# Graph attention layer with adjacency-masked heads, layer norm and residual

A Trainium2 kernel in raw Bass, and a series of changes to it. Each change is traced through the code, then its result is given.

The kernel handles 128 graphs in 32 steps of four, as a software pipeline: step t projects group t, attends for group t - 1, finishes group t - 2 and normalises group t + 1. The tensor, scalar, vector and gpsimd queues each walk their own fixed `ORDER` of tokens and the sync queue runs a fixed step without one, all with two steps peeled in front, a `Fori` over pairs of steps, and four peeled behind. The scalar queue turns `h_hi` and `h_lo` into `hT` by DMA transpose, the sync queue builds `stack` from `pairs` and `crow`, the tensor queue forms scores, values and projections in PSUM, and the scalar, vector and gpsimd queues do the elementwise work. Buffers such as `x_sb`, `y_sb`, `hT`, `v_sb` and `stack` are doubled by step parity. Ordering between queues comes from explicit semaphores, most with thresholds counted per step, for example 32 on `hT_in` for each pair of transposes.

## The inputs

The reference program's inputs, by name, type and shape:

~~~text
x: float32 [128, 128, 256]
adj: float32 [128, 128]
L0_gnn_b: float32 [128]
L1_gnn_w_qkv: float32 [256, 768]
L1_gnn_w_proj: float32 [256, 256]
L1_gnn_b_proj: float32 [256]
L1_gnn_ln_gamma: float32 [256]
L1_gnn_ln_beta: float32 [256]
~~~

## The kernel

This version passes the check below.

~~~python
from contextlib import ExitStack
import numpy as np
import concourse.bass as bass
from concourse import mybir
B, N, D = 128, 128, 256
H, HD = 8, 32
G = 4
STEPS = B // G
P = 128
DC = D // P
HC = P // HD
UNITS = G * DC
STACK = 3 * HD
ROWS = STACK + 2
WS = 16.0
MS = 32.0
MASKED = -1e30
SCALE = float(HD) ** -0.5 / (WS * WS)
EPS = 1e-5
SC_SLOTS = 3
SUM_SEL = 2.0 ** -8
ROW_SEL = 2.0 ** -8
OS = WS * ROW_SEL / SUM_SEL
P_SLOTS = 4
PAIRS = 4 * DC * G * N
DMAS = 3 * HC
ACT_CONST = 4
DVE_CONST = 14 + 2 * HC
def build(nc, x, adj, bias0, w_qkv, w_proj, b_proj, gamma, beta, out):
    F32, F16, BF16 = mybir.dt.float32, mybir.dt.float16, mybir.dt.bfloat16
    ALU, ACT, AX = mybir.AluOpType, mybir.ActivationFunctionType, mybir.AxisListType
    with ExitStack() as ctx:
        def sb(name, shape, dt=F32):
            return ctx.enter_context(nc.sbuf_tensor(name, shape, dt))
        def ps(name, shape, dt=F32):
            return ctx.enter_context(nc.psum_tensor(name, shape, dt))
        def sem(name):
            return ctx.enter_context(nc.semaphore(name))
        adj_sb = sb("adj_sb", [P, N])
        w_sb = sb("w_sb", [P, DC, 3 * D])
        wp_sb = sb("wp_sb", [P, DC, D])
        gamma_sb = sb("gamma_sb", [P, D])
        beta_sb = sb("beta_sb", [P, D])
        bproj_sb = sb("bproj_sb", [P, D])
        bproj_r1 = sb("bproj_r1", [P, D])
        bproj_r2 = sb("bproj_r2", [P, D])
        bias0_sb = sb("bias0_sb", [P, 1])
        w_hi = sb("w_hi", [P, DC, 3 * D], F16)
        w_lo = sb("w_lo", [P, DC, 3 * D], F16)
        adjT_hi = sb("adjT_hi", [P, N], F16)
        adjT_lo = sb("adjT_lo", [P, N], F16)
        mask_q = sb("mask_q", [P, HC, N], BF16)
        mask_k = sb("mask_k", [P, HC, N], BF16)
        bp_parts = sb("bp_parts", [P, 3, D], F16)
        bp_rows = sb("bp_rows", [P, D], F16)
        bias_ones = sb("bias_ones", [P, P], F16)
        identf = sb("identf", [P, P])
        ident16 = sb("ident16", [P, P], F16)
        identb = sb("identb", [P, P], BF16)
        sel_sum = sb("sel_sum", [P, UNITS, HD])
        sel_row = sb("sel_row", [P, UNITS, HC, HD], F16)
        lo_pick = sb("lo_pick", [P, HC, UNITS])
        lo_rows = sb("lo_rows", [P, 1])
        wp_hi = sb("wp_hi", [P, DC, D], F16)
        wp_lo = sb("wp_lo", [P, DC, D], F16)
        mhalf = sb("mhalf", [P, G])
        dve_cell = sb("dve_cell", [P, 2])
        pool_cell = sb("pool_cell", [P, 4])
        act_cell = sb("act_cell", [P, 1])
        x_sb = sb("x_sb", [P, 2, G, D])
        y_sb = sb("y_sb", [P, 2, G, D])
        st1 = sb("st1", [P, G, 6])
        mv1 = sb("mv1", [P, G, 2])
        negm1 = sb("negm1", [P, G])
        ve1 = sb("ve1", [P, G])
        rstd1 = sb("rstd1", [P, G])
        z_sb = sb("z_sb", [P, G, D])
        h_hi = sb("h_hi", [P, G, D], F16)
        h_lo = sb("h_lo", [P, G, D], F16)
        hT = sb("hT", [P, 2, 2, G, DC, N], F16)
        amax = sb("amax", [P, G])
        l0 = sb("l0", [P, 2, G])
        v_sb = sb("v_sb", [P, 2, G, D])
        pairs = sb("pairs", [P, 2, DC, 2, G * N], F16)
        stack = sb("stack", [P, 2, 2, H, G, N], F16)
        smax = sb("smax", [P, H, G])
        crow = sb("crow", [H * G, 2, N], F16)
        p_sb = sb("p_sb", [P, P_SLOTS, HC, N])
        pv_sb = sb("pv_sb", [P, G, DC, N])
        rsum = sb("rsum", [P, N])
        rsum16 = sb("rsum16", [P, N], F16)
        rpair = sb("rpair", [P, N], F16)
        oT = sb("oT", [P, G, DC, N])
        oT_hi = sb("oT_hi", [P, G, DC, N], F16)
        oT_lo = sb("oT_lo", [P, G, DC, N], F16)
        o_sb = sb("o_sb", [P, G, D])
        st2 = sb("st2", [P, G, 6])
        mv2 = sb("mv2", [P, G, 2])
        ve2 = sb("ve2", [P, G])
        rstd2 = sb("rstd2", [P, G])
        t_sb = sb("t_sb", [P, G, D])
        sc_ps = [ps(f"sc_ps{i}", [P, HC, N]) for i in range(SC_SLOTS)]
        a_ps = [ps(f"a_ps{i}", [P, G * N]) for i in range(2)]
        sum_ps = ps("sum_ps", [P, 4, N])
        pv_ps = ps("pv_ps", [P, 2 * DC, N])
        o_ps = ps("o_ps", [P, 2, D])
        core_load = sem("core_load")
        c_load = sem("c_load")
        pool_const = sem("pool_const")
        act_const = sem("act_const")
        dve_const = sem("dve_const")
        adjT_ps = sem("adjT_ps")
        x_loaded = sem("x_loaded")
        stats1 = sem("stats1")
        mv1_ready = sem("mv1_ready")
        norm1 = sem("norm1")
        z_ready = sem("z_ready")
        hhi_ready = sem("hhi_ready")
        hlo_ready = sem("hlo_ready")
        hT_in = sem("hT_in")
        a_psum = sem("a_psum")
        amax_ready = sem("amax_ready")
        l0_ready = sem("l0_ready")
        v_psum = sem("v_psum")
        v_ready = sem("v_ready")
        qk_psum = sem("qk_psum")
        qkhi_ready = sem("qkhi_ready")
        qklo_ready = sem("qklo_ready")
        stacked = [sem(f"stacked{j}") for j in range(DC)]
        s_psum = sem("s_psum")
        smax_ready = sem("smax_ready")
        maxT_psum = sem("maxT_psum")
        chi_ready = sem("chi_ready")
        clo_ready = sem("clo_ready")
        crow_in = sem("crow_in")
        st_psum = sem("st_psum")
        p_ready = sem("p_ready")
        pv_psum = sem("pv_psum")
        pv_ready = sem("pv_ready")
        rsum_ready = sem("rsum_ready")
        rsum16_ready = sem("rsum16_ready")
        rpair_ready = sem("rpair_ready")
        r_psum = sem("r_psum")
        oT_ready = sem("oT_ready")
        ohi_ready = sem("ohi_ready")
        olo_ready = sem("olo_ready")
        o_psum = sem("o_psum")
        o_ready = sem("o_ready")
        stats2 = sem("stats2")
        mv2_ready = sem("mv2_ready")
        norm2 = sem("norm2")
        y_init = sem("y_init")
        y_beta = sem("y_beta")
        y_o = sem("y_o")
        tg_ready = sem("tg_ready")
        y_ready = sem("y_ready")
        stored = sem("stored")
        pool_zero = sem("pool_zero")
        ms_rows = sem("ms_rows")
        xg = x.rearrange("(g b) n d -> g n b d", b=G)
        og = out.rearrange("(g b) n d -> g n b d", b=G)
        def wait(eng, s, value):
            if not isinstance(value, int) or value > 0:
                eng.wait_ge(s, value)
        def pipeline(eng, step):
            step(0, 0, True, False, False, True)
            step(1, 1, True, True, False, True)
            with eng.Fori(2, STEPS - 2, 2) as t:
                step(t, 0, True, True, True, True)
                step(t + 1, 1, True, True, True, True)
            step(STEPS - 2, 0, True, True, True, True)
            step(STEPS - 1, 1, True, True, True, False)
            step(STEPS, 0, False, True, True, False)
            step(STEPS + 1, 1, False, False, True, False)
        block = ctx.enter_context(nc.Block())
        @block.sync
        def _(sp):
            nc.sync.dma_start(x_sb[:, 0], xg[0]).then_inc(x_loaded, 16)
            nc.sync.dma_start(adj_sb[:], adj).then_inc(core_load, 16)
            nc.sync.dma_start(w_sb[:], w_qkv.rearrange("(c p) n -> p c n", p=P)).then_inc(core_load, 16)
            nc.sync.dma_start(wp_sb[:], w_proj.rearrange("(c p) n -> p c n", p=P)).then_inc(c_load, 16)
            nc.sync.dma_start(bias0_sb[:], bias0.rearrange("(p o) -> p o", o=1)).then_inc(c_load, 16)
            for vec, dst in ((gamma, gamma_sb), (beta, beta_sb), (b_proj, bproj_sb)):
                nc.sync.dma_start(dst[:], vec.rearrange("(o d) -> o d", o=1).to_broadcast([P, D])).then_inc(c_load, 16)
            def step(t, par, a, bc, d, prep):
                if bc:
                    for part, done in enumerate((chi_ready, clo_ready)):
                        sp.wait_ge(done, t)
                        row = stack[STACK + part:STACK + part + 1, 1 - par, 0].rearrange("p h b n -> p (h b) n")
                        nc.sync.dma_start(row, crow[:, part]).then_inc(crow_in, 16)
                if a:
                    for j in range(DC):
                        if j == 0:
                            wait(sp, st_psum, UNITS * (t - 1))
                        both = sp.snap(4 * t + 2 * j + 2) if not isinstance(t, int) else 4 * t + 2 * j + 2
                        wait(sp, qkhi_ready, both)
                        wait(sp, qklo_ready, both)
                        for i in range(HC):
                            head = slice(HD * i, HD * (i + 1))
                            high = bass.AP(pairs[:].tensor, HD * i * PAIRS + 2 * j * G * N,
                                           [[PAIRS, HD], [(2 * DC + 1) * G * N, 2], [1, G * N]])
                            for blk, src in enumerate((high, pairs[head, 0, j], pairs[head, 1, j])):
                                dst = stack[blk * HD:(blk + 1) * HD, par, :, HC * j + i]
                                nc.sync.dma_start(dst.rearrange("p s b n -> p s (b n)"), src).then_inc(stacked[j], 16)
            pipeline(sp, step)
        @block.tensor
        def _(pe):
            pe.wait_ge(core_load, 16 * 2)
            pe.wait_ge(pool_const, 1)
            nc.tensor.transpose(sc_ps[0][:, 0, :], adj_sb[:], identf[:]).then_inc(adjT_ps, 1)
            pe.wait_ge(pool_const, 3)
            pe.wait_ge(act_const, 2)
            pe.wait_ge(dve_const, 3)
            def layer0(t, i):
                pe.wait_ge(qkhi_ready, 4 * t + i + 1)
                pe.wait_ge(qklo_ready, 4 * t + i + 1)
                for k, (w, h) in enumerate(((adjT_hi, h_hi), (adjT_hi, h_lo), (adjT_lo, h_hi))):
                    mm = nc.tensor.matmul(a_ps[i][:], w[:], h[:, 2 * i:2 * i + 2].rearrange("p b d -> p (b d)"),
                                          start=(k == 0), stop=(k == 2))
                mm.then_inc(a_psum, 1)
            def project_qk(t, par, c):
                if c == 0:
                    pe.wait_ge(hT_in, 32 * (t + 1))
                if c < 2:
                    wait(pe, v_ready, 2 * t - 1 + c)
                else:
                    pe.wait_ge(amax_ready, 2 * t + c - 1)
                col = (c % 2) * D + (c // 2) * P
                k = 0
                for w, part in ((w_hi, 0), (w_hi, 1), (w_lo, 0)):
                    for dc in range(DC):
                        mm = nc.tensor.matmul(a_ps[c % 2][:].rearrange("p (b n) -> p b n", b=G), w[:, dc, col:col + P],
                                              hT[:, par, part, :, dc],
                                              start=(k == 0), stop=(k == 5))
                        k += 1
                mm.then_inc(qk_psum, 1)
            def project_v(t, par, i):
                pe.wait_ge(qkhi_ready, 4 * t + 3 + i)
                pe.wait_ge(qklo_ready, 4 * t + 3 + i)
                for bb in range(2):
                    k = 0
                    for part, w in ((0, w_hi), (1, w_hi), (0, w_lo)):
                        for dc in range(DC):
                            mm = nc.tensor.matmul(a_ps[i][:, bb * D:(bb + 1) * D], hT[:, par, part, 2 * i + bb, dc],
                                                  w[:, dc, 2 * D:3 * D], start=(k == 0), stop=(k == 5))
                            k += 1
                mm.then_inc(v_psum, 1)
            def scores(g, par, u):
                j, b = u // G, u % G
                if b == 0:
                    pe.wait_ge(stacked[j], 16 * DMAS * (g + 1))
                if u < SC_SLOTS:
                    wait(pe, p_ready, UNITS * (g - 1) + (8, 6, 7)[u])
                else:
                    pe.wait_ge(smax_ready, UNITS * g + u - SC_SLOTS + 1)
                to = sc_ps[u % SC_SLOTS]
                nc.tensor.matmul(to[:].rearrange("p h n -> p (h n)"), identb[:],
                                 mask_q[:].rearrange("p h n -> p (h n)"), start=True, stop=False, skip_group_check=True)
                for i in range(HC):
                    h = HC * j + i
                    mm = nc.tensor.matmul(to[:, i], stack[0:STACK, par, 0, h, b], stack[0:STACK, par, 1, h, b],
                                          start=False, stop=True, skip_group_check=True)
                mm.then_inc(s_psum, 1)
            def transpose_max(g):
                pe.wait_ge(smax_ready, UNITS * (g + 1))
                wait(pe, rsum_ready, g)
                nc.tensor.transpose(sum_ps[0:H * G, 1, :], smax[:].rearrange("p h b -> p (h b)"),
                                    identf[:]).then_inc(maxT_psum, 1)
            def scores_T(g, par, u):
                b, j = u // DC, u % DC
                if u == 0:
                    pe.wait_ge(crow_in, 32 * (g + 1))
                if u < SC_SLOTS:
                    pe.wait_ge(smax_ready, UNITS * g + 6 + u)
                else:
                    pe.wait_ge(p_ready, UNITS * g + u - SC_SLOTS + 1)
                to = sc_ps[(UNITS + u) % SC_SLOTS]
                nc.tensor.matmul(to[:].rearrange("p h n -> p (h n)"), identb[:],
                                 mask_k[:].rearrange("p h n -> p (h n)"), start=True, stop=False, skip_group_check=True)
                for i in range(HC):
                    h = HC * j + i
                    mm = nc.tensor.matmul(to[:, i], stack[0:ROWS, par, 1, h, b], stack[0:ROWS, par, 0, h, b],
                                          start=False, stop=True, skip_group_check=True)
                mm.then_inc(st_psum, 1)
            def values(g, par, u):
                b, j = u // DC, u % DC
                pe.wait_ge(p_ready, UNITS * g + u + 1)
                if j == 0:
                    if b % 2 == 0:
                        pe.wait_ge(v_ready, 2 * g + b // 2 + 1)
                    wait(pe, pv_ready, G * g + b)
                if u == 0:
                    wait(pe, oT_ready, G * g)
                    wait(pe, rsum_ready, g)
                    pe.wait_ge(clo_ready, g + 1)
                for i in range(HC):
                    h = HC * j + i
                    nc.tensor.matmul(pv_ps[HD * i:HD * (i + 1), j], v_sb[:, par, b, HD * h:HD * (h + 1)],
                                     p_sb[:, u % P_SLOTS, i], start=True, stop=True)
                for i in range(HC):
                    mm = nc.tensor.matmul(sum_ps[HD * i:HD * (i + 1), 0], sel_sum[:, u], p_sb[:, u % P_SLOTS, i],
                                          start=(u == 0), stop=(u == UNITS - 1), skip_group_check=True)
                mm.then_inc(pv_psum, 1)
            def spread(g, b):
                if b == 0:
                    pe.wait_ge(rpair_ready, g + 1)
                    pe.wait_ge(pv_ready, G * (g + 1))
                else:
                    pe.wait_ge(oT_ready, G * g + b)
                for j in range(DC):
                    mm = nc.tensor.matmul(pv_ps[:, j], sel_row[:, b * DC + j].rearrange("p h d -> p (h d)"), rpair[:],
                                          start=True, stop=True)
                mm.then_inc(r_psum, 1)
            def project_o(g, b):
                pe.wait_ge(ohi_ready, G * g + b + 1)
                pe.wait_ge(olo_ready, G * g + b + 1)
                wait(pe, o_ready, G * g + b)
                nc.tensor.matmul(o_ps[:, 0], bias_ones[:], bp_rows[:], start=True, stop=False)
                for k, (o, w) in enumerate(((oT_hi, wp_hi), (oT_hi, wp_lo), (oT_lo, wp_hi))):
                    for j in range(DC):
                        mm = nc.tensor.matmul(o_ps[:, 0], o[:, b, j], w[:, j], start=False, stop=(k == 2 and j == DC - 1))
                mm.then_inc(o_psum, 1)
            ORDER = ("S0 S1 S2 R0 S3 R1 S4 S5 R2 O0 S6 O1 R3 S7 Q0 O2 M0 Q1 O3 "
                     "L0 L1 E0 E1 E2 Q2 P0 P1 Q3 E3 P2 E4 P3 E5 V0 E6 P4 V1 P5 E7 P6 P7").split()
            def step(t, par, a, bc, d, prep):
                if isinstance(t, int) and t == 1:
                    pe.wait_ge(pool_const, 7)
                    pe.wait_ge(act_const, ACT_CONST)
                    pe.wait_ge(dve_const, DVE_CONST)
                    pe.wait_ge(ms_rows, 2)
                for what in ORDER:
                    kind, i = what[0], int(what[1])
                    if kind == "L" and a:
                        layer0(t, i)
                    elif kind == "Q" and a:
                        project_qk(t, par, i)
                    elif kind == "V" and a:
                        project_v(t, par, i)
                    elif kind == "S" and bc:
                        scores(t - 1, 1 - par, i)
                    elif kind == "M" and bc:
                        transpose_max(t - 1)
                    elif kind == "E" and bc:
                        scores_T(t - 1, 1 - par, i)
                    elif kind == "P" and bc:
                        values(t - 1, 1 - par, i)
                    elif kind == "R" and d:
                        spread(t - 2, i)
                    elif kind == "O" and d:
                        project_o(t - 2, i)
            pipeline(pe, step)
        @block.scalar
        def _(act):
            act.wait_ge(pool_zero, 4)
            act.wait_ge(adjT_ps, 1)
            nc.scalar.activation(adjT_hi[:], sc_ps[0][:, 0, :], ACT.Copy, scale=WS).then_inc(act_const, 1)
            act.wait_ge(core_load, 16 * 2)
            nc.scalar.activation(w_hi[:], w_sb[:], ACT.Copy, scale=WS).then_inc(act_const, 1)
            def later_constants():
                act.wait_ge(c_load, 16 * 5)
                nc.scalar.activation(wp_hi[:], wp_sb[:], ACT.Copy, scale=WS).then_inc(act_const, 1)
                nc.scalar.activation(bp_parts[:, 0], bproj_sb[:], ACT.Copy).then_inc(act_const, 1)
            def h_high(t, b):
                act.wait_ge(z_ready, G * t + b + 1)
                if b == 0:
                    wait(act, a_psum, 2 * t)
                    wait(act, hT_in, 32 * t)
                nc.scalar.activation(h_hi[:, b], z_sb[:, b], ACT.Relu).then_inc(hhi_ready, 1)
            def transpose_h(t, par):
                wait(act, v_psum, 2 * (t - 1))
                act.wait_ge(hhi_ready, G * (t + 1))
                act.wait_ge(hlo_ready, G * (t + 1))
                nc.scalar.activation(act_cell[:], pool_cell[:, 0:1], ACT.Copy)
                for part, h in enumerate((h_hi, h_lo)):
                    nc.scalar.dma_start_transpose(hT[:, par, part].rearrange("p b c n -> p (b c) n"),
                                                  h[:].rearrange("p b d -> p (b d)")).then_inc(hT_in, 16)
            def layer0_numbers(t, par):
                act.wait_ge(amax_ready, 2 * (t + 1))
                nc.scalar.activation(l0[:, par], amax[:], ACT.Relu, bias=bias0_sb[:, 0:1],
                                     scale=1.0 / WS).then_inc(l0_ready, 1)
            def start_y(g, par, b):
                if b == 0:
                    act.wait_ge(l0_ready, g + 1)
                    wait(act, stored, 16 * (g - 1))
                nc.scalar.activation(y_sb[:, par, b], x_sb[:, par, b], ACT.Identity,
                                     bias=l0[:, par, b:b + 1]).then_inc(y_init, 1)
            def load_x(t, par):
                wait(act, y_init, G * (t - 1))
                nc.scalar.dma_start(x_sb[:, par], xg[t]).then_inc(x_loaded, 16)
            def take_v(t, par, i):
                act.wait_ge(v_psum, 2 * t + i + 1)
                nc.scalar.activation(v_sb[:, par, 2 * i:2 * i + 2].rearrange("p b d -> p (b d)"), a_ps[i][:],
                                     ACT.Copy).then_inc(v_ready, 1)
            def qk_high(t, c):
                act.wait_ge(qk_psum, 4 * t + c + 1)
                if c % 2 == 0:
                    wait(act, stacked[c // 2], 16 * DMAS * t)
                nc.scalar.activation(pairs[:, c % 2, c // 2, c % 2], a_ps[c % 2][:], ACT.Copy).then_inc(qkhi_ready, 1)
            def max_high(g):
                act.wait_ge(maxT_psum, g + 1)
                wait(act, crow_in, 32 * g)
                nc.scalar.activation(crow[:, 0], sum_ps[0:H * G, 1, :], ACT.Copy, scale=-1.0 / MS).then_inc(chi_ready, 1)
            def exps(g, u):
                act.wait_ge(st_psum, UNITS * g + u + 1)
                wait(act, pv_psum, UNITS * g + u - P_SLOTS + 1)
                nc.scalar.activation(p_sb[:, u % P_SLOTS], sc_ps[(UNITS + u) % SC_SLOTS][:], ACT.Exp,
                                     scale=SCALE).then_inc(p_ready, 1)
            def take_pv(g, b):
                act.wait_ge(pv_psum, UNITS * g + DC * (b + 1))
                if b == 0:
                    wait(act, oT_ready, G * g)
                nc.scalar.activation(pv_sb[:, b], pv_ps[:, 0:DC], ACT.Copy).then_inc(pv_ready, 1)
            def o_high(g, b):
                act.wait_ge(oT_ready, G * g + b + 1)
                if b == 0:
                    wait(act, o_psum, G * g)
                nc.scalar.activation(oT_hi[:, b], oT[:, b], ACT.Copy).then_inc(ohi_ready, 1)
            def take_o(g, b):
                act.wait_ge(o_psum, G * g + b + 1)
                if b == 0:
                    wait(act, y_o, G * g)
                    wait(act, tg_ready, G * g)
                nc.scalar.activation(o_sb[:, b], o_ps[:, 0], ACT.Copy, scale=1.0 / (OS * WS)).then_inc(o_ready, 1)
            ORDER = ("T3 C0 C1 O0 C2 O1 Y0 C3 Q0 O2 M0 Y1 Q1 Y2 Y3 X0 E0 L0 "
                     "E1 E2 Q2 A0 O3 Q3 E3 H0 E4 A1 H1 H2 E5 E6 V0 A2 H3 E7 A3 V1 W0").split()
            def step(t, par, a, bc, d, prep):
                for what in ORDER:
                    kind, i = what[0], int(what[1])
                    if kind == "Y" and bc:
                        start_y(t - 1, 1 - par, i)
                    elif kind == "T" and isinstance(t, int) and t == 0:
                        later_constants()
                        load_x(1, 1)
                    elif kind == "L" and a:
                        layer0_numbers(t, par)
                    elif kind == "Q" and a:
                        qk_high(t, i)
                    elif kind == "V" and a:
                        take_v(t, par, i)
                    elif kind == "M" and bc:
                        max_high(t - 1)
                    elif kind == "E" and bc:
                        exps(t - 1, i)
                    elif kind == "A" and bc:
                        take_pv(t - 1, i)
                    elif kind == "O" and d:
                        take_o(t - 2, i)
                    elif kind == "C" and d:
                        o_high(t - 2, i)
                    elif kind == "X" and prep and not (isinstance(t, int) and t == 0):
                        load_x(t + 1, 1 - par)
                    elif kind == "H" and prep:
                        h_high(t + 1, i)
                    elif kind == "W" and prep:
                        transpose_h(t + 1, 1 - par)
            for b in range(G):
                h_high(0, b)
            transpose_h(0, 0)
            pipeline(act, step)
        @block.vector
        def _(dve):
            nc.vector.memset(mhalf[:], -0.5).then_inc(dve_const, 1)
            def stats_x(t, par):
                dve.wait_ge(x_loaded, 16 * (t + 1))
                wait(dve, mv1_ready, G * t)
                for b in range(G):
                    nc.vector.bn_stats(st1[:, b], x_sb[:, par, b]).then_inc(stats1, 1)
            def aggregate_x(t):
                dve.wait_ge(stats1, G * (t + 1))
                wait(dve, norm1, 3 * t)
                nc.vector.memset(dve_cell[:, 0:1], 0.0)
                for b in range(G):
                    nc.vector.bn_aggr(mv1[:, b], st1[:, b]).then_inc(mv1_ready, 1)
            def h_low(t, b):
                dve.wait_ge(hhi_ready, G * t + b + 1)
                if b == 0:
                    wait(dve, a_psum, 2 * t)
                nc.vector.scalar_tensor_tensor(h_lo[:, b], z_sb[:, b], 0.0, h_hi[:, b], ALU.max,
                                               ALU.subtract).then_inc(hlo_ready, 1)
            def layer0_max(t, i):
                dve.wait_ge(a_psum, 2 * t + i + 1)
                if i == 0:
                    wait(dve, l0_ready, t)
                nc.vector.tensor_reduce(amax[:, 2 * i:2 * i + 2], a_ps[i][:].rearrange("p (b d) -> p b d", b=2), AX.X,
                                        ALU.max).then_inc(amax_ready, 1)
            def qk_low(t, c):
                dve.wait_ge(qkhi_ready, 4 * t + c + 1)
                if c % 2 == 0:
                    wait(dve, stacked[c // 2], 16 * DMAS * t)
                nc.vector.tensor_tensor(pairs[:, 1 - c % 2, c // 2, c % 2], a_ps[c % 2][:], pairs[:, c % 2, c // 2, c % 2],
                                        ALU.subtract).then_inc(qklo_ready, 1)
            def row_max(g, u):
                j, b = u // G, u % G
                dve.wait_ge(s_psum, UNITS * g + u + 1)
                if u == 0:
                    wait(dve, maxT_psum, g)
                nc.vector.tensor_reduce(smax[:, HC * j:HC * (j + 1), b], sc_ps[u % SC_SLOTS][:], AX.X,
                                        ALU.max).then_inc(smax_ready, 1)
            def max_low(g):
                dve.wait_ge(chi_ready, g + 1)
                wait(dve, crow_in, 32 * g)
                nc.vector.scalar_tensor_tensor(crow[:, 1], sum_ps[0:H * G, 1, :], -1.0 / MS, crow[:, 0], ALU.mult,
                                               ALU.subtract).then_inc(clo_ready, 1)
            def invert_sums(g, part):
                if part == 0:
                    dve.wait_ge(pv_psum, UNITS * (g + 1))
                    nc.vector.reciprocal(rsum[:], sum_ps[:, 0, :]).then_inc(rsum_ready, 1)
                elif part == 1:
                    dve.wait_ge(rsum_ready, g + 1)
                    nc.vector.tensor_copy(rsum16[:], rsum[:]).then_inc(rsum16_ready, 1)
                else:
                    dve.wait_ge(rsum16_ready, g + 1)
                    wait(dve, r_psum, G * g)
                    nc.vector.scalar_tensor_tensor(rpair[:], rsum16[:], lo_rows[:, 0:1], rsum[:], ALU.mult,
                                                   ALU.add).then_inc(rpair_ready, 1)
            def scale_o(g, b):
                dve.wait_ge(r_psum, G * g + b + 1)
                dve.wait_ge(pv_ready, G * g + b + 1)
                if b == 0:
                    wait(dve, ohi_ready, G * g)
                    wait(dve, olo_ready, G * g)
                nc.vector.tensor_tensor(oT[:, b], pv_ps[:, 0:DC], pv_sb[:, b], ALU.mult).then_inc(oT_ready, 1)
            def stats_o(g, b):
                dve.wait_ge(o_ready, G * g + b + 1)
                nc.vector.bn_stats(st2[:, b], o_sb[:, b]).then_inc(stats2, 1)
            def aggregate_o(g):
                dve.wait_ge(stats2, G * (g + 1))
                wait(dve, norm2, 2 * g)
                wait(dve, tg_ready, G * g)
                nc.vector.memset(dve_cell[:, 1:2], 0.0)
                for b in range(G):
                    nc.vector.bn_aggr(mv2[:, b], st2[:, b]).then_inc(mv2_ready, 1)
            def finish(g, par, i):
                if i == 0:
                    dve.wait_ge(mv2_ready, G * (g + 1))
                    wait(dve, y_ready, G * g)
                if i == 1:
                    dve.wait_ge(norm2, 2 * (g + 1))
                for b in (i // 2 * 2, i // 2 * 2 + 1):
                    if i % 2 == 0:
                        nc.vector.scalar_tensor_tensor(t_sb[:, b], o_sb[:, b], mv2[:, b, 0:1], gamma_sb[:],
                                                       ALU.subtract, ALU.mult).then_inc(tg_ready, 1)
                    else:
                        dve.wait_ge(tg_ready, G * g + b + 1)
                        dve.wait_ge(y_o, G * g + b + 1)
                        nc.vector.scalar_tensor_tensor(y_sb[:, par, b], t_sb[:, b], rstd2[:, b:b + 1],
                                                       y_sb[:, par, b], ALU.mult, ALU.add).then_inc(y_ready, 1)
            ORDER = ("I0 I1 S0 I2 S1 O0 S2 O1 S3 S4 O2 S5 S6 B0 O3 S7 M0 Q0 Q1 "
                     "L0 L1 X0 X1 Q2 Q3 B1 B2 B3 G0 H0 H1 H2 F0 F1 F2 H3 F3").split()
            def step(t, par, a, bc, d, prep):
                for what in ORDER:
                    kind, i = what[0], int(what[1])
                    if kind == "I" and d:
                        invert_sums(t - 2, i)
                    elif kind == "O" and d:
                        scale_o(t - 2, i)
                    elif kind == "B" and d:
                        stats_o(t - 2, i)
                    elif kind == "G" and d:
                        aggregate_o(t - 2)
                    elif kind == "F" and d:
                        finish(t - 2, par, i)
                    elif kind == "S" and bc:
                        row_max(t - 1, i)
                    elif kind == "M" and bc:
                        max_low(t - 1)
                    elif kind == "L" and a:
                        layer0_max(t, i)
                    elif kind == "Q" and a:
                        qk_low(t, i)
                    elif kind == "X" and prep:
                        if i == 0:
                            stats_x(t + 1, 1 - par)
                        else:
                            aggregate_x(t + 1)
                    elif kind == "H" and prep:
                        h_low(t + 1, i)
            def split_core():
                dve.wait_ge(adjT_ps, 1)
                dve.wait_ge(act_const, 1)
                nc.vector.scalar_tensor_tensor(adjT_lo[:], sc_ps[0][:, 0, :], WS, adjT_hi[:], ALU.mult,
                                               ALU.subtract).then_inc(dve_const, 1)
                dve.wait_ge(core_load, 16 * 2)
                dve.wait_ge(act_const, 2)
                nc.vector.scalar_tensor_tensor(w_lo[:], w_sb[:], WS, w_hi[:], ALU.mult,
                                               ALU.subtract).then_inc(dve_const, 1)
            def later_constants():
                nc.vector.memset(bias_ones[:], OS * WS).then_inc(dve_const, 1)
                nc.vector.memset(bp_rows[:], 0.0).then_inc(dve_const, 1)
                for i in range(HC):
                    nc.vector.tensor_scalar(mask_q[:, i], adj_sb[:], 0.0, MASKED, ALU.is_equal,
                                            ALU.mult).then_inc(dve_const, 1)
                for i in range(HC):
                    nc.vector.tensor_scalar(mask_k[:, i], sc_ps[0][:, 0, :], 0.0, MASKED, ALU.is_equal,
                                            ALU.mult).then_inc(dve_const, 1)
                dve.wait_ge(c_load, 16 * 5)
                dve.wait_ge(act_const, 3)
                nc.vector.scalar_tensor_tensor(wp_lo[:], wp_sb[:], WS, wp_hi[:], ALU.mult,
                                               ALU.subtract).then_inc(dve_const, 1)
                dve.wait_ge(pool_const, 7)
                nc.vector.tensor_reduce(lo_rows[:], lo_pick[:].rearrange("p h u -> p (h u)"), AX.X,
                                        ALU.add).then_inc(dve_const, 1)
                dve.wait_ge(act_const, 4)
                nc.vector.tensor_tensor(bproj_r1[:], bproj_sb[:], bp_parts[:, 0], ALU.subtract).then_inc(dve_const, 1)
                dve.wait_ge(dve_const, DVE_CONST - 6)
                nc.vector.tensor_copy(bp_parts[:, 1], bproj_r1[:]).then_inc(dve_const, 1)
                dve.wait_ge(dve_const, DVE_CONST - 5)
                nc.vector.tensor_tensor(bproj_r2[:], bproj_r1[:], bp_parts[:, 1], ALU.subtract).then_inc(dve_const, 1)
                dve.wait_ge(dve_const, DVE_CONST - 4)
                nc.vector.tensor_copy(bp_parts[:, 2], bproj_r2[:]).then_inc(dve_const, 1)
                dve.wait_ge(dve_const, DVE_CONST - 3)
                for i in range(3):
                    nc.vector.tensor_copy(bp_rows[HD * i:HD * i + 1], bp_parts[HD * i:HD * i + 1, i]).then_inc(dve_const, 1)
            stats_x(0, 0)
            aggregate_x(0)
            split_core()
            for b in range(G):
                h_low(0, b)
            later_constants()
            pipeline(dve, step)
        @block.gpsimd
        def _(pool):
            for i, m in enumerate((identf, ident16, identb)):
                nc.gpsimd.memset(m[:], 0.0).then_inc(pool_zero, 1)
                pool.wait_ge(pool_zero, i + 1)
                nc.gpsimd.affine_select(out=m[:], in_=m[:], compare_op=ALU.not_equal, fill=1.0, base=0,
                                        pattern=[[-1, P]], channel_multiplier=1).then_inc(pool_const, 1)
            def carry_waits(cell):
                nc.gpsimd.tensor_tensor(pool_cell[:, cell:cell + 1], pool_cell[:, 0:1], pool_cell[:, 0:1], ALU.add)
            def invert_std_x(t):
                pool.wait_ge(mv1_ready, G * (t + 1))
                wait(pool, z_ready, G * t)
                carry_waits(1)
                nc.gpsimd.tensor_scalar(negm1[:], mv1[:, :, 0], -1.0, 0.0, ALU.mult, ALU.add).then_inc(norm1, 1)
                nc.gpsimd.tensor_scalar(ve1[:], mv1[:, :, 1], 1.0, EPS, ALU.mult, ALU.add).then_inc(norm1, 1)
                pool.wait_ge(norm1, 3 * t + 2)
                nc.gpsimd.tensor_tensor(rstd1[:], ve1[:], mhalf[:], ALU.pow).then_inc(norm1, 1)
            def normalise_x(t, par, b):
                if b == 0:
                    pool.wait_ge(norm1, 3 * t + 3)
                    wait(pool, hhi_ready, G * t)
                    wait(pool, hlo_ready, G * t)
                    carry_waits(2)
                nc.gpsimd.tensor_scalar(z_sb[:, b], x_sb[:, par, b], negm1[:, b:b + 1], rstd1[:, b:b + 1],
                                        ALU.add, ALU.mult).then_inc(z_ready, 1)
            def o_low(g, b):
                pool.wait_ge(ohi_ready, G * g + b + 1)
                if b == 0:
                    wait(pool, o_psum, G * g)
                nc.gpsimd.tensor_tensor(oT_lo[:, b], oT[:, b], oT_hi[:, b], ALU.subtract).then_inc(olo_ready, 1)
            def add_beta(g, par, b):
                if b == 0:
                    pool.wait_ge(y_init, G * (g + 1))
                nc.gpsimd.tensor_tensor(y_sb[:, par, b], y_sb[:, par, b], beta_sb[:], ALU.add).then_inc(y_beta, 1)
            def add_o(g, par, b):
                pool.wait_ge(o_ready, G * g + b + 1)
                if b == 0:
                    pool.wait_ge(y_beta, G * (g + 1))
                nc.gpsimd.tensor_tensor(y_sb[:, par, b], y_sb[:, par, b], o_sb[:, b], ALU.add).then_inc(y_o, 1)
            def normalise_o(g):
                pool.wait_ge(mv2_ready, G * (g + 1))
                wait(pool, y_ready, G * g)
                carry_waits(3)
                nc.gpsimd.tensor_scalar(ve2[:], mv2[:, :, 1], 1.0, EPS, ALU.mult, ALU.add).then_inc(norm2, 1)
                pool.wait_ge(norm2, 2 * g + 1)
                nc.gpsimd.tensor_tensor(rstd2[:], ve2[:], mhalf[:], ALU.pow).then_inc(norm2, 1)
            def store(g, par):
                pool.wait_ge(y_ready, G * (g + 1))
                nc.gpsimd.dma_start(og[g], y_sb[:, par]).then_inc(stored, 16)
            ORDER = ("C0 C1 Y0 C2 C3 B0 Y1 B1 Y2 B2 "
                     "X0 Z0 B3 Z1 Z2 Y3 N0 Z3 D0").split()
            def step(t, par, a, bc, d, prep):
                for what in ORDER:
                    kind, i = what[0], int(what[1])
                    if kind == "C" and d:
                        o_low(t - 2, i)
                    elif kind == "Y" and d:
                        add_o(t - 2, par, i)
                    elif kind == "B" and bc:
                        add_beta(t - 1, 1 - par, i)
                    elif kind == "X" and prep:
                        invert_std_x(t + 1)
                    elif kind == "Z" and prep:
                        normalise_x(t + 1, 1 - par, i)
                    elif kind == "N" and d:
                        normalise_o(t - 2)
                    elif kind == "D" and d:
                        store(t - 2, par)
            def later_constants():
                nc.gpsimd.memset(sel_sum[:], 0.0).then_inc(pool_zero, 1)
                nc.gpsimd.memset(sel_row[:], 0.0).then_inc(pool_zero, 1)
                nc.gpsimd.memset(lo_pick[:], 0.0).then_inc(pool_zero, 1)
                pool.wait_ge(pool_zero, 7)
                v = sel_sum[:].rearrange("p u (r e) -> p u r e", e=UNITS)
                nc.gpsimd.affine_select(out=v, in_=v, compare_op=ALU.not_equal, fill=SUM_SEL, base=0,
                                        pattern=[[1, UNITS], [0, HD // UNITS], [-1, UNITS]],
                                        channel_multiplier=0).then_inc(pool_const, 1)
                for part in range(2):
                    nc.gpsimd.affine_select(out=sel_row[:], in_=sel_row[:], compare_op=ALU.not_equal, fill=ROW_SEL,
                                            base=-UNITS * part, pattern=[[-1, UNITS], [-HD, HC], [0, HD]],
                                            channel_multiplier=1).then_inc(pool_const, 1)
                    pool.wait_ge(pool_const, 5 + part)
                nc.gpsimd.affine_select(out=lo_pick[:], in_=lo_pick[:], compare_op=ALU.not_equal, fill=-1.0, base=-UNITS,
                                        pattern=[[-HD, HC], [-1, UNITS]], channel_multiplier=1).then_inc(pool_const, 1)
                pool.wait_ge(pool_const, 7)
                for par in range(2):
                    nc.gpsimd.memset(stack[STACK:ROWS, par, 1], MS).then_inc(ms_rows, 1)
                    pool.wait_ge(ms_rows, par + 1)
            nc.gpsimd.memset(pool_cell[:], 0.0).then_inc(pool_zero, 1)
            pool.wait_ge(pool_zero, 4)
            pool.wait_ge(dve_const, 1)
            invert_std_x(0)
            for b in range(G):
                normalise_x(0, 0, b)
            later_constants()
            pool.wait_ge(c_load, 16 * 5)
            pipeline(pool, step)
            pool.wait_ge(stored, 16 * STEPS)
_INS = ["x", "adj", "L0_gnn_b", "L1_gnn_w_qkv", "L1_gnn_w_proj", "L1_gnn_b_proj", "L1_gnn_ln_gamma", "L1_gnn_ln_beta"]
def kernel(**inputs):
    import concourse.bacc as bacc
    from concourse.bass_utils import run_bass_kernel_spmd
    nc = bacc.Bacc("TRN2", target_bir_lowering=False, num_devices=1)
    arrays, args = {}, []
    for name in _INS:
        a = np.ascontiguousarray(inputs[name])
        arrays[f"in_{name}"] = a
        args.append(nc.dram_tensor(f"in_{name}", a.shape, mybir.dt.from_np(a.dtype), kind="ExternalInput").ap())
    out = nc.dram_tensor("out", (B, N, D), mybir.dt.float32, kind="ExternalOutput").ap()
    build(nc, *args, out)
    r = run_bass_kernel_spmd(nc, [arrays], core_ids=[0])
    return r.results[0]["out"]
~~~

## The check

Each version is built for the chip and then run in the instruction-level simulator with its race detector on. The run must end, and the outputs must be finite and agree with the reference within bounds. A version can fail by a data race (a PSUM bank conflict among them), a semaphore race, a deadlock, NaN or inf, wrong values, a read of memory that it has not written, or a refusal by the build. The simulator fills memory that was never written with NaN and refuses most reads of bytes that still belong to an earlier tile.

## Change 1, to the kernel above

~~~diff
--- before.py
+++ after.py
@@ -66,7 +66,7 @@
         mhalf = sb("mhalf", [P, G])
         dve_cell = sb("dve_cell", [P, 2])
         pool_cell = sb("pool_cell", [P, 4])
-        act_cell = sb("act_cell", [P, 1])
+        sp_cell = sb("sp_cell", [P, 1])
         x_sb = sb("x_sb", [P, 2, G, D])
         y_sb = sb("y_sb", [P, 2, G, D])
         st1 = sb("st1", [P, G, 6])
@@ -118,6 +118,7 @@
         hhi_ready = sem("hhi_ready")
         hlo_ready = sem("hlo_ready")
         hT_in = sem("hT_in")
+        cell_in = sem("cell_in")
         a_psum = sem("a_psum")
         amax_ready = sem("amax_ready")
         l0_ready = sem("l0_ready")
@@ -182,6 +183,18 @@
             nc.sync.dma_start(bias0_sb[:], bias0.rearrange("(p o) -> p o", o=1)).then_inc(c_load, 16)
             for vec, dst in ((gamma, gamma_sb), (beta, beta_sb), (b_proj, bproj_sb)):
                 nc.sync.dma_start(dst[:], vec.rearrange("(o d) -> o d", o=1).to_broadcast([P, D])).then_inc(c_load, 16)
+            def transpose_h(t, par):
+                free, done, cell = 2 * (t - 1), G * (t + 1), 16 * t
+                if not isinstance(t, int):
+                    free, done, cell = sp.snap(free), sp.snap(done), sp.snap(cell)
+                wait(sp, v_psum, free)
+                sp.wait_ge(hhi_ready, done)
+                sp.wait_ge(hlo_ready, done)
+                wait(sp, cell_in, cell)
+                nc.sync.dma_start(sp_cell[0:1], bias0.rearrange("(p o) -> p o", o=1)[0:1]).then_inc(cell_in, 16)
+                for part, h in enumerate((h_hi, h_lo)):
+                    nc.sync.dma_start_transpose(hT[:, par, part].rearrange("p b c n -> p (b c) n"),
+                                                h[:].rearrange("p b d -> p (b d)")).then_inc(hT_in, 16)
             def step(t, par, a, bc, d, prep):
                 if bc:
                     for part, done in enumerate((chi_ready, clo_ready)):
@@ -202,6 +215,9 @@
                             for blk, src in enumerate((high, pairs[head, 0, j], pairs[head, 1, j])):
                                 dst = stack[blk * HD:(blk + 1) * HD, par, :, HC * j + i]
                                 nc.sync.dma_start(dst.rearrange("p s b n -> p s (b n)"), src).then_inc(stacked[j], 16)
+                if prep:
+                    transpose_h(t + 1, 1 - par)
+            transpose_h(0, 0)
             pipeline(sp, step)
         @block.tensor
         def _(pe):
@@ -351,7 +367,6 @@
             pipeline(pe, step)
         @block.scalar
         def _(act):
-            act.wait_ge(pool_zero, 4)
             act.wait_ge(adjT_ps, 1)
             nc.scalar.activation(adjT_hi[:], sc_ps[0][:, 0, :], ACT.Copy, scale=WS).then_inc(act_const, 1)
             act.wait_ge(core_load, 16 * 2)
@@ -366,14 +381,6 @@
                     wait(act, a_psum, 2 * t)
                     wait(act, hT_in, 32 * t)
                 nc.scalar.activation(h_hi[:, b], z_sb[:, b], ACT.Relu).then_inc(hhi_ready, 1)
-            def transpose_h(t, par):
-                wait(act, v_psum, 2 * (t - 1))
-                act.wait_ge(hhi_ready, G * (t + 1))
-                act.wait_ge(hlo_ready, G * (t + 1))
-                nc.scalar.activation(act_cell[:], pool_cell[:, 0:1], ACT.Copy)
-                for part, h in enumerate((h_hi, h_lo)):
-                    nc.scalar.dma_start_transpose(hT[:, par, part].rearrange("p b c n -> p (b c) n"),
-                                                  h[:].rearrange("p b d -> p (b d)")).then_inc(hT_in, 16)
             def layer0_numbers(t, par):
                 act.wait_ge(amax_ready, 2 * (t + 1))
                 nc.scalar.activation(l0[:, par], amax[:], ACT.Relu, bias=bias0_sb[:, 0:1],
@@ -422,7 +429,7 @@
                     wait(act, tg_ready, G * g)
                 nc.scalar.activation(o_sb[:, b], o_ps[:, 0], ACT.Copy, scale=1.0 / (OS * WS)).then_inc(o_ready, 1)
             ORDER = ("T3 C0 C1 O0 C2 O1 Y0 C3 Q0 O2 M0 Y1 Q1 Y2 Y3 X0 E0 L0 "
-                     "E1 E2 Q2 A0 O3 Q3 E3 H0 E4 A1 H1 H2 E5 E6 V0 A2 H3 E7 A3 V1 W0").split()
+                     "E1 E2 Q2 A0 O3 Q3 E3 H0 E4 A1 H1 H2 E5 E6 V0 A2 H3 E7 A3 V1").split()
             def step(t, par, a, bc, d, prep):
                 for what in ORDER:
                     kind, i = what[0], int(what[1])
@@ -451,11 +458,8 @@
                         load_x(t + 1, 1 - par)
                     elif kind == "H" and prep:
                         h_high(t + 1, i)
-                    elif kind == "W" and prep:
-                        transpose_h(t + 1, 1 - par)
             for b in range(G):
                 h_high(0, b)
-            transpose_h(0, 0)
             pipeline(act, step)
         @block.vector
         def _(dve):
~~~

The change moves `transpose_h` from the scalar queue to the sync queue, with snapped thresholds and a DMA into `sp_cell` counted by `cell_in` replacing the `act_cell` copy, and drops the scalar wait on `pool_zero`. Two things are to be checked: whether the sync queue's registers hold each iteration's thresholds inside `Fori`, and whether `transpose_h` after the `stack` DMAs leaves no cyclic wait.

Inside `Fori`, `free`, `done` and `cell` are built from the loop register and passed through `sp.snap` in the very call whose waits use them. Every wait therefore gets the numbers of its own iteration.

In step t the sync queue's last `stack` wait is for `qkhi_ready` and `qklo_ready` at 4t + 4, raised by `Q3` on the scalar and vector queues. Both stand ahead of the `H` tokens that raise the counts `transpose_h(t + 1, 1 - par)` waits for, and `project_qk` wants that `hT` one step later. No circle forms.

What remains is the new counter. `transpose_h` runs once before the pipeline and once in each of steps 0 to 30: 32 calls, each adding 16, so `cell_in` ends at 512. `wait(sp, cell_in, cell)` stands in front of the DMA with `cell` equal to 16 * t, so its largest threshold is 496. The tensor queue's wait for 1024 on `hT_in` counts the transposes only. The last increment of `cell_in` is ordered before nothing when the program ends, although `sp_cell` feeds no output value.

Verdict: it fails with a semaphore race.

Result: the version failed with a semaphore race.

~~~text
SemaphoreRace: The program ends on core 0 but no engine of the core is ordered after these semaphore increments. Wait for each on core 0 before the program ends (a plain Pool drain also waits for Pool's own DMAs):
  semaphore $114 cell_in: SP (I-298) (incremented it to 512)
~~~

## Change 2, to the kernel above

~~~diff
--- before.py
+++ after.py
@@ -351,7 +351,6 @@
             pipeline(pe, step)
         @block.scalar
         def _(act):
-            act.wait_ge(pool_zero, 4)
             act.wait_ge(adjT_ps, 1)
             nc.scalar.activation(adjT_hi[:], sc_ps[0][:, 0, :], ACT.Copy, scale=WS).then_inc(act_const, 1)
             act.wait_ge(core_load, 16 * 2)
~~~

The change removes the scalar queue's opening wait for `pool_zero` to reach 4. Two things are to be checked: whether the `memset` of `pool_cell` is ordered before the read of `pool_cell[:, 0:1]` in `transpose_h` by the remaining waits, and whether every scalar instruction ahead of the first `transpose_h` is covered by its own semaphores.

Pool raises `pool_zero` once each for `identf`, `ident16` and `identb`, and a fourth time for `nc.gpsimd.memset(pool_cell[:], 0.0)`. It then executes `pool.wait_ge(pool_zero, 4)`, and only behind that wait do `invert_std_x(0)` and `normalise_x(0, 0, b)` run. The latter raises `z_ready`, and the scalar queue's four `h_high(0, b)` wait for it up to 4 before `transpose_h(0, 0)`. The `memset` is therefore complete before `pool_cell[:, 0:1]` is read. Later Pool writes go through `carry_waits(1)` to `carry_waits(3)`, which write columns 1 to 3 and do not write column 0.

Ahead of the first `transpose_h`, `adjT_hi` reads `sc_ps[0][:, 0, :]` behind `act.wait_ge(adjT_ps, 1)`, which the tensor queue raises after its own wait for `pool_const` and `core_load`. `w_hi` reads `w_sb` behind `core_load` at 32, the full 16 of both loads on that semaphore. Each `h_high(0, b)` reads `z_sb[:, b]` behind `z_ready` at b + 1. Every source has its own count, so the removed wait ordered nothing that these do not.

Verdict: it passes the check.

Result: the version passed the check.

## Change 3, to the kernel above

~~~diff
--- before.py
+++ after.py
@@ -370,7 +370,7 @@
                 wait(act, v_psum, 2 * (t - 1))
                 act.wait_ge(hhi_ready, G * (t + 1))
                 act.wait_ge(hlo_ready, G * (t + 1))
-                nc.scalar.activation(act_cell[:], pool_cell[:, 0:1], ACT.Copy)
+                nc.scalar.activation(act_cell[:], act_cell[:], ACT.Copy)
                 for part, h in enumerate((h_hi, h_lo)):
                     nc.scalar.dma_start_transpose(hT[:, par, part].rearrange("p b c n -> p (b c) n"),
                                                   h[:].rearrange("p b d -> p (b d)")).then_inc(hT_in, 16)
~~~

The change makes the small copy in the scalar queue's `transpose_h` read `act_cell` instead of `pool_cell[:, 0:1]`, still writing `act_cell`. Two things are to be checked: whether `act_cell` holds written data each time the copy reads it, and whether both transposes into `hT` stay behind the waits on `v_psum`, `hhi_ready` and `hlo_ready`.

`act_cell` is allocated by `act_cell = sb("act_cell", [P, 1])`, and the copy in `transpose_h` is the line that writes it. That line now names `act_cell[:]` as source and as destination. The scalar queue issues `adjT_hi`, `w_hi`, four `h_high(0, b)`, and then `transpose_h(0, 0)`. In that call the threshold on `v_psum` is -2 and is skipped, and the copy follows the waits for 4 on `hhi_ready` and `hlo_ready`. Its source is 128 rows whose first write is this same instruction's output, so it reads memory that has not been written. Calls with t of 1 and more would find an earlier copy's result, but t = 0 comes first.

The waits still stand in front of both `dma_start_transpose` lines on the one queue. The Trainium skill, in "DMA: Bandwidth & Descriptors", says that semaphore waits happen on the issuing sequencer before dispatch, so `hT` stays guarded.

The value copied reaches no output; what is broken is the check's rule on unwritten memory.

Verdict: it reads memory that it has not written, or goes out of bounds.

Result: the version read memory that it had not written, or went out of bounds.

~~~text
RuntimeError: Attempt to read data for sbuf tensor act_cell (id: 36) accessed memory that's uninitialized
~~~

## Change 4, on top of change 2

~~~diff
--- before.py
+++ after.py
@@ -66,7 +66,6 @@
         mhalf = sb("mhalf", [P, G])
         dve_cell = sb("dve_cell", [P, 2])
         pool_cell = sb("pool_cell", [P, 4])
-        act_cell = sb("act_cell", [P, 1])
         x_sb = sb("x_sb", [P, 2, G, D])
         y_sb = sb("y_sb", [P, 2, G, D])
         st1 = sb("st1", [P, G, 6])
@@ -182,6 +181,14 @@
             nc.sync.dma_start(bias0_sb[:], bias0.rearrange("(p o) -> p o", o=1)).then_inc(c_load, 16)
             for vec, dst in ((gamma, gamma_sb), (beta, beta_sb), (b_proj, bproj_sb)):
                 nc.sync.dma_start(dst[:], vec.rearrange("(o d) -> o d", o=1).to_broadcast([P, D])).then_inc(c_load, 16)
+            def transpose_h(t, par):
+                sp.wait_ge(hhi_ready, G * (t + 1))
+                wait(sp, v_psum, 2 * (t - 1))
+                nc.sync.dma_start_transpose(hT[:, par, 0].rearrange("p b c n -> p (b c) n"),
+                                            h_hi[:].rearrange("p b d -> p (b d)")).then_inc(hT_in, 16)
+                sp.wait_ge(hlo_ready, G * (t + 1))
+                nc.sync.dma_start_transpose(hT[:, par, 1].rearrange("p b c n -> p (b c) n"),
+                                            h_lo[:].rearrange("p b d -> p (b d)")).then_inc(hT_in, 16)
             def step(t, par, a, bc, d, prep):
                 if bc:
                     for part, done in enumerate((chi_ready, clo_ready)):
@@ -202,6 +209,9 @@
                             for blk, src in enumerate((high, pairs[head, 0, j], pairs[head, 1, j])):
                                 dst = stack[blk * HD:(blk + 1) * HD, par, :, HC * j + i]
                                 nc.sync.dma_start(dst.rearrange("p s b n -> p s (b n)"), src).then_inc(stacked[j], 16)
+                if prep:
+                    transpose_h(t + 1, 1 - par)
+            transpose_h(0, 0)
             pipeline(sp, step)
         @block.tensor
         def _(pe):
@@ -365,14 +375,6 @@
                     wait(act, a_psum, 2 * t)
                     wait(act, hT_in, 32 * t)
                 nc.scalar.activation(h_hi[:, b], z_sb[:, b], ACT.Relu).then_inc(hhi_ready, 1)
-            def transpose_h(t, par):
-                wait(act, v_psum, 2 * (t - 1))
-                act.wait_ge(hhi_ready, G * (t + 1))
-                act.wait_ge(hlo_ready, G * (t + 1))
-                nc.scalar.activation(act_cell[:], pool_cell[:, 0:1], ACT.Copy)
-                for part, h in enumerate((h_hi, h_lo)):
-                    nc.scalar.dma_start_transpose(hT[:, par, part].rearrange("p b c n -> p (b c) n"),
-                                                  h[:].rearrange("p b d -> p (b d)")).then_inc(hT_in, 16)
             def layer0_numbers(t, par):
                 act.wait_ge(amax_ready, 2 * (t + 1))
                 nc.scalar.activation(l0[:, par], amax[:], ACT.Relu, bias=bias0_sb[:, 0:1],
@@ -421,7 +423,7 @@
                     wait(act, tg_ready, G * g)
                 nc.scalar.activation(o_sb[:, b], o_ps[:, 0], ACT.Copy, scale=1.0 / (OS * WS)).then_inc(o_ready, 1)
             ORDER = ("T3 C0 C1 O0 C2 O1 Y0 C3 Q0 O2 M0 Y1 Q1 Y2 Y3 X0 E0 L0 "
-                     "E1 E2 Q2 A0 O3 Q3 E3 H0 E4 A1 H1 H2 E5 E6 V0 A2 H3 E7 A3 V1 W0").split()
+                     "E1 E2 Q2 A0 O3 Q3 E3 H0 E4 A1 H1 H2 E5 E6 V0 A2 H3 E7 A3 V1").split()
             def step(t, par, a, bc, d, prep):
                 for what in ORDER:
                     kind, i = what[0], int(what[1])
@@ -450,11 +452,8 @@
                         load_x(t + 1, 1 - par)
                     elif kind == "H" and prep:
                         h_high(t + 1, i)
-                    elif kind == "W" and prep:
-                        transpose_h(t + 1, 1 - par)
             for b in range(G):
                 h_high(0, b)
-            transpose_h(0, 0)
             pipeline(act, step)
         @block.vector
         def _(dve):
~~~

The change moves `transpose_h` from the scalar queue to the sync queue, issues the `h_hi` transpose before the wait on `hlo_ready`, and removes `act_cell` and its copy. Two things are to be checked: whether each transpose is held by its waits on `v_psum`, `hhi_ready` and `hlo_ready`, and whether the sync queue's order of `crow`, `stack` and `hT` DMAs lets every wait be met.

`hhi_ready` and `hlo_ready` each rise by 4 per group, so the threshold `G * (t + 1)` means all four graphs of group t are written, and each transpose stands behind the count of its own source. `v_psum` at 2(t - 1) means `project_v(t - 2, 1)` is done, the last reader of the same half of `hT`; its wait precedes both transposes. In the other direction, `h_high` waits for `hT_in` at 32t before overwriting `h_hi`, and `h_low` follows through `hhi_ready`. Both transposes are held, and all come from one queue, so the Trainium skill's ban on two transposing streams ("DMA: Bandwidth & Descriptors") is kept.

Before the pipeline, `transpose_h(0, 0)` follows every load that its producers need. In step t the queue sends `crow` rows, then `stack` rows behind counts up to 4t + 4, then `transpose_h(t + 1, 1 - par)`. The `crow` rows release `scores_T`, hence the scalar `E` tokens ahead of `H0`. `Q3` precedes `H0` on the scalar and vector queues. The new `hT` is first wanted in step t + 1, so every wait is met.

Verdict: it passes the check.

Result: the version passed the check.

## Change 5, on top of change 4

~~~diff
--- before.py
+++ after.py
@@ -66,6 +66,7 @@
         mhalf = sb("mhalf", [P, G])
         dve_cell = sb("dve_cell", [P, 2])
         pool_cell = sb("pool_cell", [P, 4])
+        sp_cell = sb("sp_cell", [P, 1])
         x_sb = sb("x_sb", [P, 2, G, D])
         y_sb = sb("y_sb", [P, 2, G, D])
         st1 = sb("st1", [P, G, 6])
@@ -117,6 +118,7 @@
         hhi_ready = sem("hhi_ready")
         hlo_ready = sem("hlo_ready")
         hT_in = sem("hT_in")
+        cell_in = sem("cell_in")
         a_psum = sem("a_psum")
         amax_ready = sem("amax_ready")
         l0_ready = sem("l0_ready")
@@ -181,14 +183,17 @@
             nc.sync.dma_start(bias0_sb[:], bias0.rearrange("(p o) -> p o", o=1)).then_inc(c_load, 16)
             for vec, dst in ((gamma, gamma_sb), (beta, beta_sb), (b_proj, bproj_sb)):
                 nc.sync.dma_start(dst[:], vec.rearrange("(o d) -> o d", o=1).to_broadcast([P, D])).then_inc(c_load, 16)
+            def touch():
+                nc.sync.dma_start(sp_cell[0:1], bias0.rearrange("(p o) -> p o", o=1)[0:1]).then_inc(cell_in, 16)
             def transpose_h(t, par):
+                wait(sp, v_psum, 2 * (t - 1))
+                sp.wait_ge(cell_in, 16 * (t + 1))
                 sp.wait_ge(hhi_ready, G * (t + 1))
-                wait(sp, v_psum, 2 * (t - 1))
-                nc.sync.dma_start_transpose(hT[:, par, 0].rearrange("p b c n -> p (b c) n"),
-                                            h_hi[:].rearrange("p b d -> p (b d)")).then_inc(hT_in, 16)
                 sp.wait_ge(hlo_ready, G * (t + 1))
-                nc.sync.dma_start_transpose(hT[:, par, 1].rearrange("p b c n -> p (b c) n"),
-                                            h_lo[:].rearrange("p b d -> p (b d)")).then_inc(hT_in, 16)
+                touch()
+                for part, h in enumerate((h_hi, h_lo)):
+                    nc.sync.dma_start_transpose(hT[:, par, part].rearrange("p b c n -> p (b c) n"),
+                                                h[:].rearrange("p b d -> p (b d)")).then_inc(hT_in, 16)
             def step(t, par, a, bc, d, prep):
                 if bc:
                     for part, done in enumerate((chi_ready, clo_ready)):
@@ -211,6 +216,7 @@
                                 nc.sync.dma_start(dst.rearrange("p s b n -> p s (b n)"), src).then_inc(stacked[j], 16)
                 if prep:
                     transpose_h(t + 1, 1 - par)
+            touch()
             transpose_h(0, 0)
             pipeline(sp, step)
         @block.tensor
~~~

The change adds `touch`, a DMA into `sp_cell` counted by `cell_in`, runs it once before the pipeline and once in each `transpose_h`, and places all waits ahead of it and both transposes. Two things are to be checked: whether the four register-valued waits in `transpose_h` fit the sync queue's registers inside `Fori`, and whether each `cell_in` wait covers every earlier write to `sp_cell`.

In the `Fori` body `transpose_h` is called for t + 1 and t + 2, each time with four waits on expressions of the loop register: one for `v_psum`, one for `cell_in` and two on `G * (t + 1)`. Each value is spent at its own wait, in the form that `sp.wait_ge(done, t)` already has on this queue. None is carried on to a later wait.

`touch()` runs once before `transpose_h(0, 0)`, and each call touches once behind its waits. Call t is thus preceded by t + 1 DMAs into `sp_cell`, and its threshold `16 * (t + 1)` is their full count. Every earlier write has landed before the next one is issued.

The last write has no such successor. Calls run for t = 0 to 31, so there are 33 touches and `cell_in` ends at 528. Call 31 waits for 512 and then issues the DMA that raises it further. The tensor queue's wait for 1024 on `hT_in` counts only the transposes. The program ends with that final increment unordered, although `sp_cell` feeds no output value.

Verdict: it fails with a semaphore race.

Result: the version failed with a semaphore race.

~~~text
SemaphoreRace: The program ends on core 0 but no engine of the core is ordered after these semaphore increments. Wait for each on core 0 before the program ends (a plain Pool drain also waits for Pool's own DMAs):
  semaphore $114 cell_in: SP (I-300) (incremented it to 528)
~~~
